# A change to a kernel

A Trainium2 kernel in raw Bass. Each change is traced through the code before it is run; then its result is given, and at the end why.

## The inputs

From the reference program:

~~~python
kernel_name = 'mk_gnn_preln_d1_gnn_r8_1a4c0d'
_drawn_inputs = setup_inputs
def setup_inputs(seed: int=0):
    np.random.seed(seed)
    _w = jnp.asarray
    def _rec_inputs():
        import jax
        import jax.numpy as jnp
        _gk = jax.random.key(seed)
        x = -0.0005121 + 1.001 * jax.random.normal(jax.random.fold_in(_gk, 1), (6250, 64), jnp.float32)
        _s = jax.random.randint(jax.random.fold_in(_gk, 2), (100000,), 0, 6250, jnp.int32)
        _d = jax.random.randint(jax.random.fold_in(_gk, 3), (100000,), 0, 6250, jnp.int32)
        _loop = jnp.arange(6250, dtype=jnp.int32)
        src = jnp.concatenate([_s, _d, _loop])
        dst = jnp.concatenate([_d, _s, _loop])
        _o = jnp.argsort(dst, stable=True)
        src = src[_o]
        dst = dst[_o]
        edge_attr_64 = -8.16379e-05 + 0.999858 * jax.random.normal(jax.random.fold_in(_gk, 12), (206250, 64), jnp.float32)
        return (x, src, dst, edge_attr_64)
    x, src, dst, edge_attr_64 = _rec_inputs()
    def _L0_gnn_setup():
        import jax, jax.numpy as jnp
        import numpy as np
        N_NODES = 6250
        N_EDGES = 200000
        HID = 64
        key = jax.random.key(seed)
        ks = jax.random.split(key, 8)
        node_feat = jax.random.normal(ks[0], (N_NODES, HID), dtype=jnp.float32)
        edge_feat = jax.random.normal(ks[1], (N_EDGES, HID), dtype=jnp.float32)
        src = jax.random.randint(ks[2], (N_EDGES,), 0, N_NODES, dtype=jnp.int32)
        dst = jax.random.randint(ks[3], (N_EDGES,), 0, N_NODES, dtype=jnp.int32)
        s1 = 1.0 / np.sqrt(HID)
        s2 = 1.0 / np.sqrt(2 * HID)
        W1 = jax.random.uniform(ks[4], (HID, 2 * HID), jnp.float32, -s1, s1)
        b1 = jax.random.uniform(ks[5], (2 * HID,), jnp.float32, -s1, s1)
        W2 = jax.random.uniform(ks[6], (2 * HID, HID), jnp.float32, -s2, s2)
        b2 = jax.random.uniform(ks[7], (HID,), jnp.float32, -s2, s2)
        return {'node_feat': node_feat, 'edge_feat': edge_feat, 'src': src, 'dst': dst, 'W1': W1, 'b1': b1, 'W2': W2, 'b2': b2}
    _L0_gnn_all = _L0_gnn_setup()
    _L0_gnn_in = {k: v for k, v in _L0_gnn_all.items() if k in ('W1', 'b1', 'W2', 'b2')}
    del _L0_gnn_all
    return {'x': x, 'src': src, 'dst': dst, 'edge_attr_64': edge_attr_64, 'L0_gnn_W1': _L0_gnn_in['W1'], 'L0_gnn_b1': _L0_gnn_in['b1'], 'L0_gnn_W2': _L0_gnn_in['W2'], 'L0_gnn_b2': _L0_gnn_in['b2']}
def setup_inputs(seed=0):
    import zlib
    import numpy as np
    out = dict(_drawn_inputs(seed))
    spreads = {}
    factors = {'L0_gnn_b1': 7.07, 'L0_gnn_b2': 3.761}
    for name, (base, spread) in spreads.items():
        noise = np.random.default_rng([zlib.crc32(name.encode()), seed]).standard_normal(out[name].shape)
        drawn = base * np.exp(spread * noise) if base else spread * noise
        out[name] = jnp.asarray(drawn.astype(out[name].dtype))
    for name, factor in factors.items():
        out[name] = (out[name] * factor).astype(out[name].dtype)
    return out
~~~

## The kernel

This version passes the check below. Parts that the changes do not touch are left out, as marked.

~~~python
import numpy as np
import concourse.bass as bass
from concourse import mybir
from contextlib import ExitStack
def build_gnn_layer(nc, x, src, dst, edge, w1, b1, w2, b2, out):
    f32, i32, bf16 = mybir.dt.float32, mybir.dt.int32, mybir.dt.bfloat16
    ALU = mybir.AluOpType
    ACT = mybir.ActivationFunctionType
    AX = mybir.AxisListType
    P = 128
    N, F = x.shape
    E = dst.shape[0]
    HID = w1.shape[1]
    EPS = 1e-5
    NT = -(-N // P)
    NLAST = N - (NT - 1) * P
    SLOTS = 64
    LAST = NT // 2
    DTS = LAST + 1
    HALF = 56
    assert NT % 2 == 1 and 2 * HALF >= NLAST and HALF % 8 == 0
    ROWP, STEP = 125, 66
    PER = E // ROWP
# ... lines 24 to 29 stand in the diff
    SLOT_EDGES = 4
    TILES_E = CK * KK
    BATCH = 32
    HI = 50
# ... lines 34 to 48 left out
    def share(number, first, last, turn):
        if not first <= turn <= last:
            return range(0)
# ... lines 52 to 57 stand in the diff
        def sb(name, shape, dt=f32):
            return ctx.enter_context(nc.sbuf_tensor(name, shape, dt))
        def ps(name, shape, dt=f32):
            return ctx.enter_context(nc.psum_tensor(name, shape, dt))
        def sem(name):
            return ctx.enter_context(nc.semaphore(name))
        x_sb = sb("x_sb", [P, NT, F])
        h_sb = sb("h_sb", [P, NT, F])
        h_parts = sb("h_parts", [P, NT, 3, F], bf16)
        counts = [sb(f"counts{b}", [P, NT, 2 * P], bf16) for b in range(2)]
        arena = [counts[b][:, :, :].rearrange("p s q -> p (s q)") for b in range(2)]
        edges = [sb(f"edges{b}", [P, CK, KK * F]) for b in range(SLOT_EDGES)]
# ... lines 70 to 92 stand in the diff
        shift_f = sb("shift_f", [P, 1])
        cnt = [sb(f"cnt{b}", [P, 2]) for b in range(2)]
        node_f = sb("node_f", [P, NT + 1])
        g2 = [sb(f"g2_{b}", [P, 2, STEP], i32) for b in range(2)]
        below = [sb(f"below{b}", [P, 2, STEP], bf16) for b in range(2)]
        ell_idx = [sb(f"ell_idx{b}", [P, 2], i32) for b in range(2)]
# ... lines 99 to 107 left out
        pad_sb = sb("pad_sb", [SLOTS, 2])
        low_row = sb("low_row", [P, 2, CK])
        win_tab = sb("win_tab", [P, 2, CK, W])
        iota_lo = sb("iota_lo", [P, P], bf16)
# ... lines 112 to 116 left out
        ones_b = sb("ones_b", [P, P], bf16)
# ... lines 118 to 122 left out
        var = sb("var", [P, NT])
        std = sb("std", [P, NT])
        rstd = sb("rstd", [P, NT])
        eps_col = sb("eps_col", [P, 1])
        w1_sb = sb("w1_sb", [2 * F, HID])
        w2_sb = sb("w2_sb", [HID, F])
        b1_col = sb("b1_col", [HID, 1])
        b2_all = sb("b2_all", [P, F])
# ... lines 131 to 138 stand in the diff
        flag_f = sb("flag_f", [1, 1])
        flag_i = sb("flag_i", [1, 1], i32)
        g_dst = sb("g_dst", [P, 1], i32)
# ... lines 142 to 154 left out
        row_ps = turn_ps[:, 208:208 + NT]
        shift_ps = turn_ps[:, 260:261]
# ... lines 157 to 172 stand in the diff
        shifted, shift_made = sem("shifted"), sem("shift_made")
        idx_made, r0_set, r0_made = sem("idx_made"), sem("r0_set"), sem("r0_made")
        ell_in = [sem("ell_in0"), sem("ell_in1")]
        matched, turned, codes_made = sem("matched"), sem("turned"), sem("codes_made")
        hots_made, counted, copied = sem("hots_made"), sem("counted"), sem("copied")
        dst_rows_in = [sem("dst_rows_in0"), sem("dst_rows_in1")]
        rel_made, rel_turned, rel_copied, e_hots = sem("rel_made"), sem("rel_turned"), sem("rel_copied"), sem("e_hots")
        edges_in = [sem(f"edges_in{b}") for b in range(SLOT_EDGES)]
        edges_done, sums_done = sem("edges_done"), sem("sums_done")
        agg_copied, hid_made, relu_made = sem("agg_copied"), sem("hid_made"), sem("relu_made")
        rows_made, rows_added = sem("rows_made"), sem("rows_added")
        rows_out = [sem("rows_out0"), sem("rows_out1")]
        far_found, worst_made, worst_turned, flag_made = (
            sem("far_found"), sem("worst_made"), sem("worst_turned"), sem("flag_made"))
        def bc(ap, shape):
            return ap.to_broadcast(shape)
# ... lines 189 to 203 stand in the diff
                    sp.dma_start(x_sb[:, lo:full, :],
                                 x[lo * P:full * P, :].rearrange("(t p) f -> p t f", p=P)).then_inc(x_in[s], 16)
                    if hi == NT:
# ... lines 207 to 221 stand in the diff
                    for c in range(0, CK, CK // 2):
                        sp.dma_start(edges[t % SLOT_EDGES][:, c:c + CK // 2, :],
                                     edge[bass.ds(first + c * CHUNK, RANGE // 2), :].rearrange(
# ... lines 225 to 229 left out
                def store_rows(f):
                    sp.wait_ge(rows_added, f + 1)
                    if f < LAST:
                        sp.dma_start(out[2 * f * P:(2 * f + 2) * P, :].rearrange("(h p) f -> p h f", p=P),
# ... lines 234 to 240 stand in the diff
                        _, firsts = nc.values_load_multi_w_load_instructions(
                            r0_i[0:1, 2 * j:2 * j + 2], engines=[mybir.EngineType.SP], min_val=0, max_val=E - RANGE,
                            skip_runtime_bounds_check_because="held to the last range of edges")
                    else:
                        firsts = [E - RANGE]
                    if j >= 2:
# ... lines 247 to 255 stand in the diff
                        store_rows(j - 2)
                store_rows(DTS - 2)
                store_rows(DTS - 1)
                sp.wait_ge(h_out, 16)
                sp.wait_ge(rows_out[0], 16 * (LAST // 2 + 1))
# ... lines 261 to 286 stand in the diff
                        act.wait_ge(hots_made, 4 * (j - 1))
                    nc.scalar.copy(codes[j % 2][:, :, :, :],
                                   bc(codes_ps.rearrange("p (c i o) -> p c i o", c=2, o=1), [P, 2, P, 2])
# ... lines 290 to 297 left out
                def copy_agg(f):
# ... lines 299 to 302 left out
                    cols = 2 * P if f < LAST else 2 * HALF
                    nc.scalar.copy(agg_sb[:, 0:cols], sum_ps[f % 2][:, 0:cols]).then_inc(agg_copied, 1)
                def relu(f):
                    act.wait_ge(hid_made, f + 1)
                    act.wait_ge(w_in, 80)
                    if f >= 1:
                        act.wait_ge(rows_made, f)
                    cols = 2 * P if f < LAST else 2 * HALF
                    nc.scalar.activation(hid_sb[:, 0:cols], hid_ps[:, 0:cols], ACT.Relu,
                                         bias=b1_col[:, 0:1]).then_inc(relu_made, 1)
                def copy_counts(j, u):
                    g = step_index(j, u)
                    act.wait_ge(counted, g + 1)
                    half = P if j < LAST else HALF
                    nc.scalar.copy(
# ... lines 318 to 335 stand in the diff
                            take_codes(j + 1)
                relu(DTS - 2)
# ... lines 338 to 340 left out
            def _(pool):
                steps = [0]
                def chain(instruction):
                    steps[0] += 1
                    instruction.then_inc(pool_step, 1)
                    pool.wait_ge(pool_step, steps[0])
# ... lines 347 to 367 left out
                def edge_tables():
                    last_shift = float(NLAST - (31 * 4 + 16))
                    nc.gpsimd.tensor_scalar(tile_base[:, :], iota_p[0:2 * CK, :], float(CK), None, ALU.is_ge)
                    nc.gpsimd.tensor_scalar(low_row[:, 0, :], low_raw[:, 0:CK], 0.0, float(P - W), ALU.max, ALU.min)
                    chain(nc.gpsimd.tensor_scalar(low_row[:, 1, :], low_raw[:, 0:CK], last_shift, 0.0, ALU.add, ALU.max))
                    nc.gpsimd.tensor_scalar(tile_base[:, :], tile_base[:, :], float(P), None, ALU.mult)
                    chain(nc.gpsimd.tensor_scalar(low_row[:, 1, :], low_row[:, 1, :], float(P - W), None, ALU.min))
                    for v in range(2):
                        last = nc.gpsimd.tensor_tensor(
                            win_tab[:, v, :, :],
                            bc(iota_w[:, :].rearrange("p (o w) -> p o w", o=1), [P, CK, W]),
                            bc(low_row[:, v, :].rearrange("p (c o) -> p c o", o=1), [P, CK, W]), ALU.add)
                    chain(last)
                    pool.sem_inc(const_made, 1)
                def gather_rows(j):
                    if j >= 2:
                        pool.wait_ge(below_made, j - 1)
                    for h in range(tiles_in(j)):
                        t = 2 * j + h
                        nc.gpsimd.indirect_dma_start(
                            out=g2[j % 2][:, h, :], out_offset=None, in_=dst.rearrange("(r e) -> r e", e=STEP),
# ... lines 389 to 394 stand in the diff
                    for h in range(n):
                        last = nc.gpsimd.tensor_scalar(below[j % 2][:, h, :], g2[j % 2][:, h, :],
                                                       node_f[:, 2 * j + h:2 * j + h + 1], None, ALU.is_lt)
                    last.then_inc(below_made, 1)
                def place_ranges(j):
                    n = tiles_in(j)
                    if j >= 2:
                        pool.wait_ge(ell_in[j % 2], 32 * (j // 2))
                    pool.wait_ge(rp_made, j + 1)
# ... lines 404 to 410 stand in the diff
                    else:
                        pool.wait_ge(shift_made, 1)
                        nc.gpsimd.tensor_copy(ell_idx[j % 2][0:HALF, 1:2], shift_f[0:HALF, :]).then_inc(idx_made, 1)
                def gather_slots(j):
                    pool.wait_ge(idx_made, j + 1 + (j == LAST))
                    if j >= 2:
                        pool.wait_ge(turned, j - 1)
                    for h in range(2):
# ... lines 419 to 425 stand in the diff
                    n = tiles_in(j)
                    pool.wait_ge(dst_rows_in[j % 2], 32 * (j // 2) + 16 * n)
                    if j >= 2:
                        pool.wait_ge(rel_turned, j - 1)
# ... lines 430 to 458 stand in the diff
                                                ALU.add).then_inc(bias_added, 1)
                make_rel(DTS - 1)
            @block.vector
            def _(dve):
                steps = [0]
                def chain(instruction):
                    steps[0] += 1
                    instruction.then_inc(dve_step, 1)
                    dve.wait_ge(dve_step, steps[0])
# ... lines 468 to 470 left out
                def subtract_mean(s):
                    at = slice(CUTS[s], CUTS[s + 1])
                    dve.wait_ge(x_in[s], 16 * x_slice_dmas(s))
                    chain(nc.vector.tensor_reduce(mean[:, at], x_sb[:, at, :], AX.X, ALU.add))
                    chain(nc.vector.tensor_scalar(mean[:, at], mean[:, at], 1.0 / F, None, ALU.mult))
                    nc.vector.tensor_tensor(h_sb[:, at, :], x_sb[:, at, :], per_node(mean, s),
                                            ALU.subtract).then_inc(mean_sub, 1)
                def variance(s):
                    at = slice(CUTS[s], CUTS[s + 1])
                    dve.wait_ge(squared, s + 1)
                    nc.vector.tensor_reduce(var[:, at], sq_sb[:, at, :], AX.X, ALU.add).then_inc(var_made, 1)
                def normalize():
                    dve.wait_ge(std_made, 1)
                    chain(nc.vector.reciprocal(rstd[:, :], std[:, :]))
                    for s in range(SLICES):
                        part = h_sb[:, CUTS[s]:CUTS[s + 1], :]
                        nc.vector.scalar_tensor_tensor(out=part, in0=part, scalar=0.0, in1=per_node(rstd, s),
                                                       op0=ALU.max, op1=ALU.mult).then_inc(h_made, 1)
                def find_rows():
                    dve.wait_ge(dst_in, 48)
# ... lines 491 to 520 stand in the diff
                    n = tiles_in(j)
# ... lines 522 to 524 left out
                def match(j):
                    dve.wait_ge(ell_in[j % 2], 32 * (j // 2 + 1))
                    if j >= 2:
                        dve.wait_ge(turned, j - 1)
                    words = ell[j % 2][:, :, :, :].rearrange("p h s w -> p (h s w)")
                    nodes, his = words.bitcast(f32)[:, 1::2], words.bitcast(bf16)[:, 1::4]
                    for h in range(2):
                        at = slice(h * SLOTS, (h + 1) * SLOTS)
                        col = 2 * j + h
                        last = nc.vector.scalar_tensor_tensor(out=hi_m[j % 2][:, at], in0=nodes[:, at],
                                                              scalar=node_f[:, col:col + 1], in1=his[:, at],
                                                              op0=ALU.not_equal, op1=ALU.add)
                    last.then_inc(matched, 1)
                def hots(j, b):
                    n = 4 * j + b
                    pairs = batch_pairs(j, b)
                    first = b * BATCH
                    dve.wait_ge(codes_made, j + 1)
                    if n >= 2:
                        dve.wait_ge(counted, batch_end(n - 2) + 1)
                    def one(out_ap, table_ap, which, width):
                        return nc.vector.tensor_tensor(
                            out_ap.rearrange("p i (a t) -> p i a t", t=2),
                            bc(table_ap.rearrange("p (o a t) -> p o a t", o=1, t=2), [P, pairs, width // 2, 2]),
                            bc(codes[j % 2][:, which, first:first + pairs, :].rearrange("p i (o t) -> p i o t", o=1),
                               [P, pairs, width // 2, 2]), ALU.is_equal)
                    one(lo_hot[n % 2][:, 0:pairs, :], iota_lo[:, :], 0, P)
                    one(hi_hot[n % 2][:, 0:pairs, :], iota_hi[:, :], 1, HI).then_inc(hots_made, 1)
                def edge_hots(m, h):
# ... lines 554 to 557 left out
                    nc.vector.tensor_tensor(
# ... lines 559 to 561 left out
                        ALU.is_equal).then_inc(e_hots, 1)
                def add_rows(f):
# ... lines 564 to 569 left out
                    nc.vector.tensor_tensor(o_sb[f % 2][:, 0:n, :],
                                            out_ps[:, 0:n * F].rearrange("p (h f) -> p h f", f=F),
                                            x_sb[:, 2 * f:2 * f + n, :], ALU.add).then_inc(rows_added, 1)
# ... lines 573 to 578 stand in the diff
                        last = nc.vector.tensor_scalar(far_c[:, v, 1, :], low_row[:, v, :], iota_p[:, 0:1], None, ALU.is_le)
                    chain(last)
                    chain(nc.vector.tensor_reduce(far_t[:, 1:5], far_c[:, :, :, :], AX.X, ALU.add))
                    nc.vector.tensor_scalar(far_t[:, 1:5:2], far_t[:, 1:5:2], -float(CHUNK), None, ALU.mult)
                    chain(nc.vector.tensor_scalar(far_t[:, 2:5:2], far_t[:, 2:5:2], float(CHUNK), None, ALU.mult))
# ... lines 584 to 597 stand in the diff
                def make_flag():
                    dve.wait_ge(worst_turned, 1)
                    chain(nc.vector.tensor_reduce(flag_f[:, :], worst_ps[0:1, :], AX.X, ALU.max))
                    chain(nc.vector.tensor_scalar(flag_f[:, :], flag_f[:, :], 0.0, 1.0, ALU.max, ALU.min))
                    nc.vector.tensor_copy(flag_i[:, :], flag_f[:, :]).then_inc(flag_made, 1)
# ... lines 603 to 624 stand in the diff
                            edge_hots(j - 1, 1)
                        if b == 1 and j + 1 < DTS:
# ... lines 627 to 641 left out
                add_rows(DTS - 1)
            @block.tensor
# ... lines 644 to 653 stand in the diff
                def turn_codes(j):
# ... lines 655 to 661 left out
                def turn_rel(j):
# ... lines 663 to 668 left out
                    for k in range(KK):
                        last = nc.tensor.transpose(rel_ps[:, k * 2 * CK:k * 2 * CK + n],
                                                   rel_rows[j % 2][0:n, k:CHUNK:KK], ident[0:n, 0:n])
                    last.then_inc(rel_turned, 1)
                def count(j, u):
# ... lines 674 to 679 left out
                    for i in range(8):
                        at = u % 4 * 8 + i
                        for h in range(2):
                            rows = slice(h * SLOTS, (h + 1) * SLOTS)
                            last = nc.tensor.matmul(count_ps[g % 2][:, h, i * NT:(i + 1) * NT],
                                                    lo_hot[n % 2][rows, at, :], hi_hot[n % 2][rows, at, 0:NT],
                                                    start=True, stop=True)
                    last.then_inc(counted, 1)
# ... lines 688 to 700 left out
                def edge_sums(m, h, tiles):
                    t = 2 * m + h
                    for i in tiles:
# ... lines 704 to 712 left out
                        if i == TILES_E - 1:
                            last.then_inc(edges_done, 1)
# ... lines 715 to 717 left out
                def hidden(f):
                    cols = 2 * P if f < LAST else 2 * HALF
# ... lines 720 to 724 left out
                def rows(f):
                    pe.wait_ge(relu_made, f + 1)
                    for h in range(tiles_in(f)):
                        n = P if f < LAST else NLAST
                        last = nc.tensor.matmul(out_ps[0:n, h * F:(h + 1) * F], hid_sb[:, h * P:h * P + n], w2_sb[:, :],
                                                start=True, stop=True)
                    last.then_inc(rows_made, 1)
                turn_codes(0)
                for j in range(DTS + 1):
                    m, f = j - 1, j - 2
                    for v in range(8):
# ... lines 736 to 738 left out
                        if f >= 0 and v == 0:
                            if f == 0:
                                pe.wait_ge(w_in, 80)
# ... lines 742 to 744 left out
                        if m >= 0:
# ... lines 746 to 752 stand in the diff
                            if v == 7:
                                last.then_inc(sums_done, 1)
# ... lines 755 to 761 left out
                        if j == LAST - 2 and v == 6:
                            pe.wait_ge(rp_made, DTS)
# ... lines 764 to 766 left out
                        if j == LAST and v == 4:
                            pe.wait_ge(r0_set, LAST)
                            pe.wait_ge(rel_copied, DTS)
# ... lines 770 to 779 left out
        g_cleared, g_in, g_gath, g_hots, g_sums, g_adds, g_cols, g_turn = [
            sem(s) for s in ("g_cleared", "g_in", "g_gathered", "g_hot_made", "g_summed", "g_added", "g_col_made", "g_turn")]
        g_hid, g_relu, g_rows, g_out_made, g_out = [
            sem(s) for s in ("g_hid_made", "g_relu_made", "g_rows_made", "g_out_made", "g_out")]
# ... lines 784 to 789 left out
        with nc.If(anew):
            with nc.Block() as block:
                @block.sync
                def _(sp):
                    def load(lo, n):
                        sp.wait_ge(g_adds, n * NT + 1)
# ... lines 796 to 908 left out
~~~

## The check

Each version is built for the chip and then run in the instruction-level simulator with its race detector on. The run must end, and the outputs must be finite and agree with the reference within bounds. A version can fail by a data race, a semaphore race, a deadlock, NaN or inf, wrong values, a read of memory that it has not written, or a refusal by the build. The simulator fills memory that was never written with NaN and refuses most reads of bytes that still belong to an earlier tile. The race detector takes semaphore waits and drains, with what follows from them, as order. Queue order serves between TensorE's matmuls and transposes, except in the row-tile case below; on another engine it does not order a compute instruction's write after an earlier compute instruction's read, whatever the distance. It also counts as data races, when nothing orders them, two engines on one PSUM bank and 32-partition quadrant, reads included; two matmuls from different row tiles of one tiling mode into one bank and quadrant; and two Pool instructions in which different Q7 cores both read or both write the same 16 partitions, the cores being counted from each operand's start partition. A wait on an engine's compute instruction covers its earlier compute instructions. Most reads of SBUF or PSUM bytes last written under another tensor's name are refused, padding included.

## Change 1, to the kernel above

~~~diff
--- before.py
+++ after.py
@@ -24,6 +24,10 @@
     PR = PER // STEP
     ROWS = ROWP * PR
     assert ROWS * STEP == E
+    PR_A = 4
+    PER_A, PER_B = PR_A * STEP, (PR - PR_A) * STEP
+    E_A = ROWP * PER_A
+    EARLY = 3
     CK, KK, W = 18, 2, 24
     CHUNK = P * KK
     RANGE = CK * CHUNK
@@ -52,6 +56,7 @@
         n, t = last - first + 1, turn - first
         return range(number * t // n, number * (t + 1) // n)
     h_dram = nc.dram_tensor("h_rows", (P * NT, F), f32, kind="Internal").ap()
+    comb_early = nc.dram_tensor("comb_early", (E_A + SLOTS, 2), i32, kind="Internal").ap()
     comb_dram = nc.dram_tensor("comb_rows", (E + SLOTS, 2), i32, kind="Internal").ap()
     ctx = ExitStack()
     with ctx:
@@ -70,23 +75,31 @@
         e_hot = [sb(f"e_hot{b}", [P, TILES_E, W]) for b in range(2)]
         lo_hot = [sb(f"lo_hot{b}", [P, BATCH, P], bf16) for b in range(2)]
         hi_hot = [sb(f"hi_hot{b}", [P, BATCH, HI], bf16) for b in range(2)]
-        dst_sb = sb("dst_sb", [ROWP, PER + 1], i32)
-        comb_sb = arena[0][0:ROWP, 0:4 * PER]
-        src_sb = arena[0][0:ROWP, 4 * PER:6 * PER].bitcast(i32)
-        a_eq = arena[0][0:ROWP, 6 * PER:6 * PER + PR * NT]
-        assert 6 * PER + PR * NT <= NT * 2 * P
+        dst_sb = sb("dst_sb", [ROWP, PER], i32)
+        dst_next = sb("dst_next", [ROWP, 2], i32)
+        comb_a = arena[0][0:ROWP, 0:4 * PER_A]
+        comb_b = arena[1][0:ROWP, 2 * NT * F:2 * NT * F + 4 * PER_B]
+        src_sb = lo_hot[1][:, :, :].rearrange("p i w -> p (i w)")[0:ROWP, 0:2 * PER].bitcast(i32)
+        a_eq = arena[0][0:ROWP, 4 * PER_A:4 * PER_A + PR * HI]
+        assert 2 * NT * F + 4 * PER_B <= NT * 2 * P and 2 * PER <= BATCH * P
         sq_sb = arena[1][:, 0:2 * NT * F].bitcast(f32).rearrange("p (t f) -> p t f", f=F)
         l_hot = arena[1][0:ROWP, 2 * NT * F:2 * NT * F + PR * P]
-        a_lt = arena[1][0:ROWP, 2 * NT * F + PR * P:2 * NT * F + PR * (P + NT)]
-        assert 2 * NT * F + PR * (P + NT) <= NT * 2 * P
+        a_lt = arena[1][0:ROWP, 2 * NT * F + PR * P:2 * NT * F + PR * (P + HI)]
+        assert 2 * NT * F + PR * (P + HI) <= NT * 2 * P
         hi_i = edges[2][:, :, :].rearrange("p c e -> p (c e)")[0:ROWP, 0:PER].bitcast(i32)
         lo_i = edges[3][:, :, :].rearrange("p c e -> p (c e)")[0:ROWP, 0:PER].bitcast(i32)
         agg = arena[0].bitcast(f32)
-        out_of_order = h_sb[0:ROWP, :, :].rearrange("p t f -> p (t f)")[:, 0:PER]
+        combs = [comb_a, comb_b]
+        comb_codes = [ap.rearrange("p (e q) -> p e q", q=4) for ap in combs]
+        comb_nodes = [ap.bitcast(f32).rearrange("p (e q) -> p e q", q=2)[:, :, 1] for ap in combs]
+        rest_sb = sq_sb
+        def tops(ap):
+            return ap[:, :, :].rearrange("p t f -> p (t f)").bitcast(bf16).rearrange("p (t f q) -> p t f q", t=NT, q=2)[:, :, :, 1]
+        out_of_order = h_sb[0:ROWP, :, :].rearrange("p t f -> p (t f)")[:, 0:PER + 1]
         first_a = sb("first_a", [ROWP, PR], i32)
         first_b = sb("first_b", [ROWP, PR], i32)
-        first_af = sb("first_af", [ROWP, PR, 1], bf16)
-        first_bf = sb("first_bf", [ROWP, PR, 1], bf16)
+        first_af = sb("first_af", [ROWP, PR, 2], bf16)
+        first_bf = sb("first_bf", [ROWP, PR, 2], bf16)
         row_i = sb("row_i", [P, NT], i32)
         row_base = sb("row_base", [P, NT])
         rp_f = sb("rp_f", [P, NT + 1])
@@ -131,8 +144,8 @@
         agg_sb = sb("agg_sb", [P, 2 * P])
         hid_sb = sb("hid_sb", [P, 2 * P])
         o_sb = [sb(f"o_sb{b}", [P, 2, F]) for b in range(2)]
-        far_w = sb("far_w", [P, 6])
-        far_t = sb("far_t", [P, 6])
+        far_w = sb("far_w", [P, 7])
+        far_t = sb("far_t", [P, 7])
         far_d = sb("far_d", [P, 3, NT])
         far_c = sb("far_c", [P, 2, 2, CK])
         worst = sb("worst", [P, 1])
@@ -157,16 +170,19 @@
         next_ps = turn_ps[:, 264:264 + NT]
         base_ps = turn_ps[:, 320:320 + NT]
         worst_ps = turn_ps[:, 376:376 + P]
-        SLICES = 2
+        SLICES = 4
         CUTS = [NT * s // SLICES for s in range(SLICES + 1)]
-        dst_in, src_in, w_in = sem("dst_in"), sem("src_in"), sem("w_in")
+        dst_in, next_in, w_in = sem("dst_in"), sem("next_in"), sem("w_in")
+        src_in = [sem("src_in0"), sem("src_in1")]
         x_zero = sem("x_zero")
         x_in = [sem(f"x_in{s}") for s in range(SLICES)]
         const_made, pool_step, dve_step = sem("const_made"), sem("pool_step"), sem("dve_step")
-        split_made, comb_made, comb_out = sem("split_made"), sem("comb_made"), sem("comb_out")
+        split_made, early_out, comb_out = sem("split_made"), sem("early_out"), sem("comb_out")
+        comb_made = [sem("comb_made0"), sem("comb_made1")]
         first_made, rows_found, rows_made_idx = sem("first_made"), sem("rows_found"), sem("rows_made_idx")
         mean_sub, squared, var_made, std_made = sem("mean_sub"), sem("squared"), sem("var_made"), sem("std_made")
         h_made, h_out, part_made, rest_made = sem("h_made"), sem("h_out"), sem("part_made"), sem("rest_made")
+        rest_in_parts = sem("rest_in_parts")
         bias_added = sem("bias_added")
         rows_in = [sem("rows_in0"), sem("rows_in1")]
         below_made, cnt_made, rp_made = sem("below_made"), sem("cnt_made"), sem("rp_made")
@@ -189,15 +205,15 @@
         with nc.Block() as block:
             def x_slice_dmas(s):
                 return (CUTS[s] < NT - 1) + (CUTS[s + 1] == NT)
+            cols = [slice(0, PER_A), slice(PER_A, PER)]
+            def chunk(ap, c):
+                return ap[0:E_A].rearrange("(p e) -> p e", p=ROWP) if c == 0 else ap[E_A:E].rearrange("(p e) -> p e", p=ROWP)
+            def comb_rows(ap):
+                return ap.rearrange("(p e) w -> p (e w)", p=ROWP)
             @block.sync
             def _(sp):
-                sp.dma_start(dst_sb[:, 0:PER], dst.rearrange("(p e) -> p e", e=PER)).then_inc(dst_in, 16)
-                with nc.allow_non_contiguous_dma(reason="the first dst of each following row"):
-                    sp.dma_start(dst_sb[0:ROWP - 1, PER:PER + 1],
-                                 dst[PER:E].rearrange("(p e) -> p e", e=PER)[:, 0:1]).then_inc(dst_in, 16)
-                sp.dma_start(dst_sb[ROWP - 1:ROWP, PER:PER + 1],
-                             dst[E - 1:E].rearrange("(p e) -> p e", e=1)).then_inc(dst_in, 16)
-                sp.dma_start(src_sb, src.rearrange("(p e) -> p e", e=PER)).then_inc(src_in, 16)
+                sp.dma_start(dst_sb[:, cols[0]], chunk(dst, 0)).then_inc(dst_in, 16)
+                sp.dma_start(dst_sb[0:64, cols[1]], chunk(dst, 1)[0:64, :]).then_inc(dst_in, 16)
                 for s in range(SLICES):
                     lo, hi = CUTS[s], CUTS[s + 1]
                     full = min(hi, NT - 1)
@@ -207,15 +223,10 @@
                         sp.wait_ge(x_zero, 1)
                         sp.dma_start(x_sb[0:NLAST, NT - 1, :], x[(NT - 1) * P:N, :]).then_inc(x_in[s], 16)
                 sp.wait_ge(const_made, 1)
+                sp.dma_start(comb_early[E_A:E_A + SLOTS, :], pad_sb[:, :].bitcast(i32)).then_inc(early_out, 16)
                 sp.dma_start(comb_dram[E:E + SLOTS, :], pad_sb[:, :].bitcast(i32)).then_inc(comb_out, 16)
-                sp.wait_ge(comb_made, 3)
-                sp.dma_start(comb_dram[0:E, :].rearrange("(p e) w -> p (e w)", p=ROWP),
-                             comb_sb.bitcast(i32)).then_inc(comb_out, 16)
-                sp.dma_start(w1_sb[0:F, :], w1[:, :]).then_inc(w_in, 16)
-                sp.dma_start(w1_sb[F:2 * F, :], w1[:, :]).then_inc(w_in, 16)
-                sp.dma_start(w2_sb[:, :], w2[:, :]).then_inc(w_in, 16)
-                sp.dma_start(b1_col[:, :], b1[:].rearrange("(p o) -> p o", o=1)).then_inc(w_in, 16)
-                sp.dma_start(b2_all[:, :], b2[:].rearrange("(o f) -> o f", o=1).to_broadcast([P, F])).then_inc(w_in, 16)
+                sp.wait_ge(comb_made[0], 3)
+                sp.dma_start(comb_rows(comb_dram[0:E_A, :]), comb_a.bitcast(i32)).then_inc(comb_out, 16)
                 def load_edges(t, first):
                     if t >= SLOT_EDGES:
                         sp.wait_ge(edges_done, t - SLOT_EDGES + 1)
@@ -234,7 +245,12 @@
                                      o_sb[f % 2][:, :, :]).then_inc(rows_out[f % 2], 16)
                     else:
                         sp.dma_start(out[2 * f * P:N, :], o_sb[f % 2][0:NLAST, 0, :]).then_inc(rows_out[f % 2], 16)
-                sp.wait_ge(comb_made, 3)
+                def load_weights():
+                    sp.dma_start(w1_sb[0:F, :], w1[:, :]).then_inc(w_in, 16)
+                    sp.dma_start(w1_sb[F:2 * F, :], w1[:, :]).then_inc(w_in, 16)
+                    sp.dma_start(w2_sb[:, :], w2[:, :]).then_inc(w_in, 16)
+                    sp.dma_start(b1_col[:, :], b1[:].rearrange("(p o) -> p o", o=1)).then_inc(w_in, 16)
+                    sp.dma_start(b2_all[:, :], b2[:].rearrange("(o f) -> o f", o=1).to_broadcast([P, F])).then_inc(w_in, 16)
                 for j in range(DTS):
                     if j < LAST:
                         sp.wait_ge(r0_made, j + 1)
@@ -247,9 +263,22 @@
                         sp.wait_ge(rel_made, j - 1)
                     for h in range(tiles_in(j)):
                         load_dst_rows(j, h, firsts[h])
+                    if j == 1:
+                        sp.wait_ge(comb_made[1], 3)
+                        sp.dma_start(comb_rows(comb_dram[E_A:E, :]), comb_b.bitcast(i32)
+                                     ).then_inc(comb_out, 16)
+                        load_weights()
                     for h in range(tiles_in(j)):
                         load_edges(2 * j + h, firsts[h])
-                    if j == 1:
+                    if j == 2:
+                        with nc.allow_non_contiguous_dma(reason="the dst that follows each row"):
+                            sp.dma_start(dst_next[:, 0:1], dst[PER_A:PER_A + E_A].rearrange("(p e) -> p e", e=PER_A)[:, 0:1]
+                                         ).then_inc(next_in, 16)
+                            sp.dma_start(dst_next[0:ROWP - 1, 1:2],
+                                         dst[E_A + PER_B:E].rearrange("(p e) -> p e", e=PER_B)[:, 0:1]).then_inc(next_in, 16)
+                        sp.dma_start(dst_next[ROWP - 1:ROWP, 1:2], dst[E - 1:E].rearrange("(p e) -> p e", e=1)
+                                     ).then_inc(next_in, 16)
+                    if j == 3:
                         sp.wait_ge(h_made, SLICES)
                         sp.dma_start(h_dram.rearrange("(t p) f -> p t f", p=P), h_sb[:, :, :]).then_inc(h_out, 16)
                     if j >= 2:
@@ -261,26 +290,37 @@
                 sp.wait_ge(rows_out[1], 16 * ((LAST + 1) // 2))
             @block.scalar
             def _(act):
-                comb4 = comb_sb.rearrange("p (e q) -> p e q", q=4)
+                act.dma_start(dst_sb[64:ROWP, cols[1]], chunk(dst, 1)[64:ROWP, :]).then_inc(dst_in, 16)
+                for c in range(2):
+                    act.dma_start(src_sb[:, cols[c]], chunk(src, c)).then_inc(src_in[c], 16)
                 act.wait_ge(dst_in, 48)
-                nc.scalar.copy(comb_sb.bitcast(f32).rearrange("p (e q) -> p e q", q=2)[:, :, 1],
-                               dst_sb[:, 0:PER]).then_inc(comb_made, 1)
-                act.wait_ge(split_made, 1)
-                nc.scalar.copy(comb4[:, :, 1], hi_i).then_inc(comb_made, 1)
-                act.wait_ge(split_made, 2)
-                nc.scalar.copy(comb4[:, :, 0], lo_i).then_inc(comb_made, 1)
+                for c in range(2):
+                    if c == 1:
+                        act.wait_ge(rows_found, 1)
+                    nc.scalar.copy(comb_nodes[c], dst_sb[:, cols[c]]).then_inc(comb_made[c], 1)
+                    if c == 0:
+                        act.wait_ge(split_made, 1)
+                        nc.scalar.copy(comb_codes[c][:, :, 1], hi_i[:, cols[c]]).then_inc(comb_made[c], 1)
+                        act.wait_ge(split_made, 2)
+                        nc.scalar.copy(comb_codes[c][:, :, 0], lo_i[:, cols[c]]).then_inc(comb_made[c], 1)
+                        act.wait_ge(comb_made[c], 3)
+                        act.dma_start(comb_rows(comb_early[0:E_A, :]), comb_a.bitcast(i32)
+                                      ).then_inc(early_out, 16)
                 for s in range(SLICES):
                     at = slice(CUTS[s], CUTS[s + 1])
                     act.wait_ge(mean_sub, s + 1)
                     nc.scalar.activation(sq_sb[:, at, :], h_sb[:, at, :], ACT.Square).then_inc(squared, 1)
-                act.wait_ge(var_made, SLICES)
-                nc.scalar.activation(std[:, :], var[:, :], ACT.Sqrt, bias=eps_col[:, 0:1],
-                                     scale=1.0 / F).then_inc(std_made, 1)
-                act.wait_ge(h_made, SLICES)
-                nc.scalar.copy(h_parts[:, :, 0, :], h_sb[:, :, :]).then_inc(part_made, 1)
+                def root():
+                    act.wait_ge(var_made, SLICES)
+                    nc.scalar.activation(std[:, :], var[:, :], ACT.Sqrt, bias=eps_col[:, 0:1],
+                                         scale=1.0 / F).then_inc(std_made, 1)
                 def take_part(part):
-                    act.wait_ge(rest_made, part)
-                    nc.scalar.copy(h_parts[:, :, part, :], sq_sb).then_inc(part_made, 1)
+                    if part == 0:
+                        act.wait_ge(h_made, SLICES)
+                        nc.scalar.copy(h_parts[:, :, 0, :], tops(h_sb)).then_inc(part_made, 1)
+                    else:
+                        act.wait_ge(rest_made, 1)
+                        nc.scalar.copy(h_parts[:, :, 1, :], tops(rest_sb)).then_inc(part_made, 1)
                 def take_codes(j):
                     act.wait_ge(turned, j + 1)
                     if j >= 2:
@@ -318,18 +358,24 @@
                         counts[j % 2][:, :, 0:2 * half].rearrange("p s (h i) -> p h s i", h=2)[:, :, :, 8 * u:8 * u + 8],
                         count_ps[g % 2][:, :, 0:8 * NT].rearrange("p h (i s) -> p h s i", s=NT)).then_inc(copied, 1)
                 take_codes(0)
+                root()
                 for j in range(DTS + 1):
                     f = j - 2
                     if f >= 0:
                         copy_agg(f)
+                    if j == 0:
+                        act.wait_ge(comb_out, 32)
+                    if j == 1:
+                        act.wait_ge(rest_in_parts, 1)
+                        act.wait_ge(comb_out, 48)
                     for u in range(steps_of(j) if j < DTS else 0):
                         copy_counts(j, u)
                         if u == 1 and f >= 0:
                             relu(f)
                         if j == 0 and u == 3:
+                            take_part(0)
+                        if j == 0 and u == 11:
                             take_part(1)
-                        if j == 0 and u == 10:
-                            take_part(2)
                         if u == min(7, steps_of(j) - 1):
                             take_rel(j)
                         if u == 9 and j + 1 < DTS:
@@ -389,6 +435,8 @@
                             in_offset=bass.IndirectOffsetOnAxis(ap=row_i[:, t:t + 1], axis=0)).then_inc(rows_in[j % 2], 16)
                 def find_below(j):
                     n = tiles_in(j)
+                    if j < EARLY:
+                        return
                     pool.wait_ge(rows_in[j % 2], 32 * (j // 2) + 16 * n)
                     if j >= 2:
                         pool.wait_ge(cnt_made, j - 1)
@@ -404,7 +452,8 @@
                     if j < LAST:
                         nc.gpsimd.tensor_scalar(r0_f[0:1, 2 * j:2 * j + n], rp_f[0:1, 2 * j:2 * j + n],
                                                 float(E - RANGE), None, ALU.min).then_inc(r0_set, 1)
-                    nc.gpsimd.tensor_copy(ell_idx[j % 2][:, 0:n], rp_f[:, 2 * j:2 * j + n]).then_inc(idx_made, 1)
+                    nc.gpsimd.tensor_scalar(ell_idx[j % 2][:, 0:n], rp_f[:, 2 * j:2 * j + n],
+                                            float(E_A if j < EARLY else E), None, ALU.min).then_inc(idx_made, 1)
                     if j < LAST:
                         pool.wait_ge(r0_set, j + 1)
                         nc.gpsimd.tensor_copy(r0_i[0:1, 2 * j:2 * j + n], r0_f[0:1, 2 * j:2 * j + n]).then_inc(r0_made, 1)
@@ -419,7 +468,7 @@
                         rows = HALF if j == LAST and h == 1 else P
                         nc.gpsimd.indirect_dma_start(
                             out=ell[j % 2][0:rows, h, :, :].rearrange("p s w -> p (s w)"), out_offset=None,
-                            in_=comb_dram[:, :],
+                            in_=(comb_early if j < EARLY else comb_dram)[:, :],
                             in_offset=bass.IndirectOffsetOnAxis(ap=ell_idx[j % 2][0:rows, h:h + 1], axis=0)
                         ).then_inc(ell_in[j % 2], 16)
                 def make_rel(j):
@@ -430,29 +479,38 @@
                     nc.gpsimd.tensor_scalar(rel_rows[j % 2][0:n * CK, :], dst_rows[j % 2][0:n * CK, :],
                                             float(2 * j * P), tile_base[0:n * CK, 0:1],
                                             ALU.subtract, ALU.subtract).then_inc(rel_made, 1)
-                def rest_of_h(part):
-                    whole = h_sb[:, :, :] if part == 0 else sq_sb
-                    pool.wait_ge(part_made, part + 1)
-                    if part:
-                        pool.wait_ge(rest_made, part)
-                    nc.gpsimd.tensor_tensor(sq_sb, whole, h_parts[:, :, part, :], ALU.subtract).then_inc(rest_made, 1)
+                def rests_of_h():
+                    pool.wait_ge(h_made, SLICES)
+                    nc.gpsimd.tensor_tensor(rest_sb, h_sb[:, :, :], tops(h_sb), ALU.subtract).then_inc(rest_made, 1)
+                    pool.wait_ge(rest_made, 1)
+                    nc.gpsimd.tensor_tensor(h_parts[:, :, 2, :], rest_sb, tops(rest_sb), ALU.subtract
+                                            ).then_inc(rest_in_parts, 1)
+                def cast_split():
+                    pool.wait_ge(split_made, 3)
+                    nc.gpsimd.tensor_copy(comb_codes[1][:, :, 1], hi_i[:, cols[1]]).then_inc(comb_made[1], 1)
+                    pool.wait_ge(split_made, 4)
+                    nc.gpsimd.tensor_copy(comb_codes[1][:, :, 0], lo_i[:, cols[1]]).then_inc(comb_made[1], 1)
+                edge_tables()
                 pool.wait_ge(rows_made_idx, 1)
                 gather_rows(0)
                 for j in range(DTS):
-                    if j + 1 < DTS:
+                    if j == 1:
+                        cast_split()
+                    if j + 1 < DTS and j + 1 != 2:
                         gather_rows(j + 1)
                     find_below(j)
                     place_ranges(j)
                     if j == 0:
-                        pool.wait_ge(comb_out, 32)
+                        pool.wait_ge(early_out, 32)
+                    if j == EARLY:
+                        pool.wait_ge(comb_out, 48)
                     gather_slots(j)
-                    if j == 0:
-                        edge_tables()
-                    if j < 2:
-                        rest_of_h(j)
                     if j >= 1:
                         make_rel(j - 1)
-                    if j == 2:
+                    if j == 1:
+                        rests_of_h()
+                        gather_rows(2)
+                    if j == 3:
                         pool.wait_ge(w_in, 80)
                         nc.gpsimd.tensor_tensor(x_sb[:, :, :], x_sb[:, :, :],
                                                 bc(b2_all[:, :].rearrange("p (o f) -> p o f", o=1), [P, NT, F]),
@@ -491,30 +549,40 @@
                     firsts = dst_sb[:, 0:PER:STEP]
                     nc.vector.tensor_scalar(first_a[:, :], firsts, 7, None, ALU.logical_shift_right)
                     chain(nc.vector.tensor_scalar(first_b[:, :], firsts, P - 1, None, ALU.bitwise_and))
-                    nc.vector.tensor_copy(first_af[:, :, 0], first_a[:, :])
-                    chain(nc.vector.tensor_copy(first_bf[:, :, 0], first_b[:, :]))
+                    for values, source in ((first_af, first_a), (first_bf, first_b)):
+                        last = nc.vector.tensor_copy(values[:, :, :],
+                                                     bc(source[:, :].rearrange("p (k o) -> p k o", o=1), [ROWP, PR, 2]))
+                    chain(last)
                     dve.wait_ge(const_made, 1)
                     def against(out_ap, table_ap, values, width, op):
                         return nc.vector.tensor_tensor(
-                            out_ap.rearrange("p (k w) -> p k w", w=width),
-                            bc(table_ap.rearrange("p (o w) -> p o w", o=1), [ROWP, PR, width]),
-                            bc(values[:, :, :], [ROWP, PR, width]), op)
+                            out_ap.rearrange("p (k w t) -> p k w t", w=width // 2, t=2),
+                            bc(table_ap.rearrange("p (o w t) -> p o w t", o=1, t=2), [ROWP, PR, width // 2, 2]),
+                            bc(values[:, :, :].rearrange("p k (o t) -> p k o t", o=1), [ROWP, PR, width // 2, 2]), op)
                     against(l_hot, iota_lo[0:ROWP, :], first_bf, P, ALU.is_gt)
-                    against(a_eq, iota_lo[0:ROWP, 0:NT], first_af, NT, ALU.is_equal)
-                    against(a_lt, iota_lo[0:ROWP, 0:NT], first_af, NT, ALU.is_gt).then_inc(first_made, 1)
-                def split_src():
-                    dve.wait_ge(src_in, 16)
-                    nc.vector.tensor_scalar(hi_i, src_sb, 7, 1, ALU.logical_shift_right,
+                    against(a_eq, iota_lo[0:ROWP, 0:HI], first_af, HI, ALU.is_equal)
+                    against(a_lt, iota_lo[0:ROWP, 0:HI], first_af, HI, ALU.is_gt).then_inc(first_made, 1)
+                def split_src(c):
+                    dve.wait_ge(src_in[c], 16)
+                    nc.vector.tensor_scalar(hi_i[:, cols[c]], src_sb[:, cols[c]], 7, 1, ALU.logical_shift_right,
                                             ALU.logical_shift_left).then_inc(split_made, 1)
-                    nc.vector.tensor_scalar(lo_i, src_sb, P - 1, None, ALU.bitwise_and).then_inc(split_made, 1)
+                    nc.vector.tensor_scalar(lo_i[:, cols[c]], src_sb[:, cols[c]], P - 1, None,
+                                            ALU.bitwise_and).then_inc(split_made, 1)
                 def take_rows():
                     dve.wait_ge(rows_found, 1)
                     chain(nc.vector.tensor_scalar(row_base[:, :], row_ps, -1.0, 0.0, ALU.add, ALU.max))
                     nc.vector.tensor_copy(row_i[:, :], row_base[:, :]).then_inc(rows_made_idx, 1)
                     dve.wait_ge(rows_made_idx, 1)
                     chain(nc.vector.tensor_scalar(row_base[:, :], row_base[:, :], float(STEP), None, ALU.mult))
+                def find_below(j):
+                    dve.wait_ge(rows_in[j % 2], 32 * (j // 2 + 1))
+                    nc.vector.tensor_tensor(below[j % 2][:, :, :], g2[j % 2][:, :, :],
+                                            bc(node_f[:, 2 * j:2 * j + 2].rearrange("p (h o) -> p h o", o=1), [P, 2, STEP]),
+                                            ALU.is_lt).then_inc(below_made, 1)
                 def count_below(j):
                     n = tiles_in(j)
+                    if j < EARLY:
+                        find_below(j)
                     dve.wait_ge(below_made, j + 1)
                     nc.vector.tensor_reduce(cnt[j % 2][:, 0:n], below[j % 2][:, 0:n, :], AX.X, ALU.add).then_inc(cnt_made, 1)
                 def set_pointers(j):
@@ -573,6 +641,7 @@
                 def limits():
                     nc.vector.memset(far_t[:, 0:1], float(SLOTS))
                     nc.vector.memset(far_t[:, 5:6], 0.0)
+                    nc.vector.memset(far_t[:, 6:7], float(E_A - SLOTS))
                     for v in range(2):
                         nc.vector.tensor_scalar(far_c[:, v, 0, :], low_row[:, v, :], float(W - 1), iota_p[:, 0:1],
                                                 ALU.add, ALU.is_lt)
@@ -584,14 +653,18 @@
                 def how_far():
                     dve.wait_ge(far_found, 1)
                     dve.wait_ge(h_out, 16)
+                    dve.wait_ge(next_in, 48)
                     nc.vector.memset(far_w[:, :], 0.0)
-                    chain(nc.vector.tensor_tensor(out_of_order, dst_sb[:, 0:PER], dst_sb[:, 1:PER + 1], ALU.is_gt))
+                    nc.vector.tensor_tensor(out_of_order[:, 0:PER - 1], dst_sb[:, 0:PER - 1], dst_sb[:, 1:PER], ALU.is_gt)
+                    chain(nc.vector.tensor_tensor(out_of_order[:, PER - 1:PER + 1], dst_sb[:, PER_A - 1:PER:PER_B],
+                                                  dst_next[:, :], ALU.is_gt))
                     nc.vector.tensor_reduce(far_w[0:ROWP, 5:6], out_of_order, AX.X, ALU.max)
                     nc.vector.tensor_tensor(far_d[:, 0, :], next_ps, rp_f[:, 0:NT], ALU.subtract)
                     chain(nc.vector.tensor_tensor(far_d[:, 1, :], base_ps, rp_f[:, 0:NT], ALU.subtract))
                     chain(nc.vector.tensor_tensor(far_d[:, 2, :], far_d[:, 0, :], far_d[:, 1, :], ALU.subtract))
                     nc.vector.tensor_reduce(far_w[:, 0:1], far_d[:, 0, :], AX.X, ALU.max)
                     nc.vector.tensor_reduce(far_w[:, 1:3], far_d[:, 1:3, 0:NT - 1], AX.X, ALU.max)
+                    nc.vector.tensor_copy(far_w[:, 6:7], base_ps[:, 2 * EARLY:2 * EARLY + 1])
                     chain(nc.vector.tensor_copy(far_w[:, 3:5], far_d[:, 1:3, NT - 1]))
                     chain(nc.vector.tensor_tensor(far_w[:, :], far_w[:, :], far_t[:, :], ALU.subtract))
                     nc.vector.tensor_reduce(worst[:, :], far_w[:, :], AX.X, ALU.max).then_inc(worst_made, 1)
@@ -603,22 +676,26 @@
                 nc.vector.memset(x_sb[:, NT - 1, :], 0.0).then_inc(x_zero, 1)
                 nc.vector.memset(eps_col[:, :], EPS)
                 find_rows()
-                split_src()
+                split_src(0)
                 take_rows()
-                for s in range(SLICES):
-                    subtract_mean(s)
+                subtract_mean(0)
                 count_below(0)
                 set_pointers(0)
+                for s in range(1, SLICES):
+                    subtract_mean(s)
+                match(0)
                 for s in range(SLICES):
                     variance(s)
-                normalize()
+                split_src(1)
                 count_below(1)
                 set_pointers(1)
-                match(0)
+                hots(0, 0)
+                normalize()
                 dve.wait_ge(const_made, 3)
                 for j in range(DTS):
                     for b in range(batches_of(j)):
-                        hots(j, b)
+                        if j > 0 or b > 0:
+                            hots(j, b)
                         if b == 0 and j >= 1:
                             edge_hots(j - 1, 0)
                         if b == 1 and j >= 1:
@@ -644,10 +721,10 @@
             def _(pe):
                 pe.wait_ge(first_made, 1)
                 for k in range(PR):
-                    nc.tensor.matmul(row_ps, l_hot[:, k * P:(k + 1) * P], a_eq[:, k * NT:(k + 1) * NT],
+                    nc.tensor.matmul(row_ps, l_hot[:, k * P:(k + 1) * P], a_eq[:, k * HI:k * HI + NT],
                                      start=(k == 0), stop=False, skip_group_check=True)
                 for k in range(PR):
-                    last = nc.tensor.matmul(row_ps, ones_b[0:ROWP, :], a_lt[:, k * NT:(k + 1) * NT],
+                    last = nc.tensor.matmul(row_ps, ones_b[0:ROWP, :], a_lt[:, k * HI:k * HI + NT],
                                             start=False, stop=(k == PR - 1), skip_group_check=True)
                 last.then_inc(rows_found, 1)
                 pe.wait_ge(const_made, 2)
@@ -746,7 +823,8 @@
                             if v == 0:
                                 pe.wait_ge(copied, step_index(m, 0) + steps_of(m))
                                 if m == 0:
-                                    pe.wait_ge(part_made, 3)
+                                    pe.wait_ge(part_made, 2)
+                                    pe.wait_ge(rest_in_parts, 1)
                                 if m >= 2:
                                     pe.wait_ge(agg_copied, m - 1)
                             last = sums(m, share(NT, 0, 7, v))
~~~

### Trace

1. The hunks in order.
- Constants: `PR_A`=4, `PER_A`=264, `PER_B`=1386, `E_A`=33000, `EARLY`=3.
- DRAM `comb_early` is added.
- `dst_sb` loses a column and `dst_next` is new. `comb_a` sits in arena[0], `comb_b` in arena[1], `src_sb` in lo_hot[1]. `a_eq` and `a_lt` widen to `HI`.
- `far_w` and `far_t` become 7 wide.
- `SLICES` becomes 4. Semaphores `next_in`, `src_in[2]`, `early_out`, `comb_made[2]` and `rest_in_parts` are new.
- sync: dst loads split, the comb stores move, weights load at j==1, `dst_next` at j==2, h at j==3.
- scalar: loads, comb copies per chunk, `take_part` by top halves, new waits on `comb_out`.
- Pool: early `find_below` returns, index clamp, `comb_early` gathers, `rests_of_h`, `cast_split`, moved `edge_tables`.
- vector: `against` in pairs, split by chunk, `find_below`, `how_far`, new opening order.
- tensor: the `HI` pitch, and waits on `part_made` 2 and `rest_in_parts`.

2. Edge layout. N=6250, NT=49, E=206250, PER=1650, PR=25. Chunk 0 places edge p*264+e, chunk 1 places 33000+p*1386+e. Are `dst_sb[:, 0:PER:STEP]` still the firsts of 66-edge rows? 264, 1386 and 33000 are multiples of 66, so the same 3125 values appear, permuted. The matmuls only count them, so `row_ps` is unchanged. `dst_in` gets three increments of 16, and both readers wait for 48.

3. Views. `a_eq` occupies 1056..2306 of arena[0]. In arena[1], `l_hot` is 6272..9472, `a_lt` 9472..10722 and `comb_b` 6272..11816 of 12544. `comb_b` overlaps the operands of the row matmuls. The scalar copy has `act.wait_ge(rows_found, 1)`; Pool's casts wait for `split_made` 3, which vector raises after its `rows_found` wait in `take_rows`. Those overwrites are ordered.

4. `src_sb` lies in lo_hot[1]. `hots(0, 0)` writes lo_hot[0]; `hots(0, 1)` writes lo_hot[1], after `split_src(1)` has read it. In between, `chain(nc.vector.reciprocal(...))` in `normalize` waits on a later vector instruction, which covers the read. `hi_i` and `lo_i` in edges[2] and edges[3] are overwritten by t=2,3 at j==1, after `sp.wait_ge(comb_made[1], 3)`; chunk 0's readers are covered by `comb_made[0]` 3.

5. Could the opening deadlock? Vector reaches `match(0)`, needing `ell_in[0]` 32. Pool gathers after `early_out` 32, from the pad (sync) and `comb_a` (scalar, after `split_made` 2). Vector has done `split_src(0)` by then. `variance` needs `squared`; scalar needs `mean_sub`, issued before `match(0)`. `hots(0, 0)` needs `codes_made` 1; scalar reaches `take_codes(0)` after its squares. `root()` needs `var_made` 4, already raised. Pool's `cast_split` needs `split_made` 4, raised before `hots(0, 0)`. Nothing circular appears.

6. `below_made` now has two incrementing engines. Can Pool's fourth increment precede vector's third? At j=2 Pool waits for `rp_made` 3 in `place_ranges(2)`, which follows `count_below(2)`; its own increment comes at j=3. Ordered. For `rows_in[0]`, `gather_rows(2)` waits for `below_made` 1, after vector's wait for 32.

7. Early gathers: tiles 0 to 5 are nodes 0..767, about 25344 edges. The index is clamped to `E_A`, and 33000+64 rows exist. `far_w[:, 6:7]` compares the base of tile 6 with 32936, so it does not force the fallback. `out_of_order` columns 263 and 1649 meet `dst_next`, written by three DMAs and awaited at 48.

8. Truncated parts: the top half of h, the top half of the remainder, then the rest in bf16; that carries 24 bits. `copy_counts(1, 0)` overwrites `rest_sb`, which scalar's `take_part(1)` read at u==11. Pool's reads are covered by the `rest_in_parts` wait. For scalar's own read, the `count` body is left out in part; if it waits on `copied` for its double PSUM buffer, the read is covered.

9. Now `comb_out`. Increments, all DMAs issued by sync: the pad `comb_dram[E:E + SLOTS, :]` (16), `comb_a` to `comb_dram[0:E_A, :]` (16), and at j==1 `comb_b` to `comb_dram[E_A:E, :]` (16). Waits: scalar at j==0 `act.wait_ge(comb_out, 32)`, scalar at j==1 for 48, Pool at `EARLY` for 48. The two waits for 48 need all three. The wait for 32 is meant for pad plus `comb_a`, since `copy_counts(0, 0)` then overwrites arena[0], which the `comb_a` DMA reads. Can the third DMA supply part of 32?

10. What gates `comb_b`? Sync passes `r0_made` 2, loads dst rows, then `sp.wait_ge(comb_made[1], 3)`. The three increments are scalar's `comb_nodes[1]` copy, before its loop, and Pool's two casts, after `split_made` 3 and 4. Vector raises these after `match(0)`, whose chain leads back to `early_out` 32, not to `comb_out`. `r0_made` 2 comes from Pool's `place_ranges(1)`, fed by `set_pointers(1)`; vector issues that ahead of `hots(0, 0)`, so no count of step 0 is needed. No printed line makes sync, Pool or vector wait on `comb_out`, or on anything scalar does after its wait for 32, before `comb_b` is issued.

11. Does the sync queue order them? The Trainium skill's DMA page says completion is not FIFO per issuing engine, and warns that DMAs in flight sharing one semaphore can let a wait pass on the later one's engine increments. So pad plus `comb_b` can meet 32 with `comb_a` unfinished, and `copy_counts(0, 0)` may then write bytes that DMA is still reading. The early store of `comb_a` uses another semaphore and does not cover the second store. The finding stands: different increments can meet this wait.

12. Remaining places. Weights now load at j==1; relu, PE and Pool wait for `w_in` 80. `h_out` at j==3 is awaited in `how_far`; PE's part waits precede `far_found`. Operands are SBUF for Pool, and the `base_ps` read is on vector. SBUF growth is a few hundred bytes per partition. None of these fails on printed lines.

13. Weighing: layout, values and progress close. The shared `comb_out` with the partial wait for 32 does not; it exists on every schedule as an unordered increment, and the resulting arena[0] overwrite is its consequence. The forecast is a semaphore race; a data race on arena[0] is the next possible label.

Verdict before the run: it fails with a semaphore race (chance of passing: 17 in 100).

### Result

The version failed with a semaphore race.

~~~text
SemaphoreRace: SP (I-114) increments semaphore 115:comb_out from 32 to 48 and is not ordered after Activation (I-1093)'s wait for it >= 32, which can be met by SP (I-62) (incremented it to 16), SP (I-64) (incremented it to 32) and also by SP (I-64) (incremented it to 32) and this update: on hardware the wait may pass after either.
~~~

## Trying a fix

Steps 9 to 11 found this fault: Activation I-1093 is the wait for 32, I-62 the pad, I-64 the `comb_a` store, I-114 the `comb_b` store. I-114 must follow both counted completions; one sync wait before it supplies that, and keeps both waits for 48.

~~~diff
--- before.py
+++ after.py
@@ -265,4 +265,5 @@
                         load_dst_rows(j, h, firsts[h])
                     if j == 1:
+                        sp.wait_ge(comb_out, 32)
                         sp.wait_ge(comb_made[1], 3)
                         sp.dma_start(comb_rows(comb_dram[E_A:E, :]), comb_b.bitcast(i32)
~~~

With the wait, `comb_b` is issued only once the pad and `comb_a` have fully landed, so its 16 can no longer stand in for theirs. Both counted stores precede it on sync and need nothing later, so no cycle arises; no memory or semaphore is added. The remaining risk is a hidden second fault, such as scalar's `take_part(1)` read of `rest_sb` before `copy_counts(1, 0)`, whose cover likely lies in left-out lines. Chance of passing: 84 in 100.

The patched version passed the check.

The run confirms that the added `sp.wait_ge(comb_out, 32)` ends the reported race; it shows nothing of a chip, where the patched version was not run. The patch cures the fault. It gives up one overlap: at `j == 1` sync cannot issue the `comb_b` store, the weights or that turn's edges before the `comb_a` store lands. The guess about scalar's `take_part(1)` read was not tested alone. The try's "must follow both counted completions" is stricter than the rule, which would also allow I-114 to be ordered after scalar's wait.

## Why change 1 failed

For a wait for at least a count, an increment that it did not count is safe when ordered after the wait, or after the increments that it counted. The rule behind the message also rests on the Trainium skill's DMA page: the engine completions of two DMAs in flight can fill one count. Before the change 32 was the full total of `comb_out`, and Pool waited for it ahead of the gathers that `copy_counts(0, 0)` depends on.

Results on a chip could be harmed (not run): `copy_counts(0, 0)` writes arena[0], where `comb_a` lies, while its store to `comb_dram` may still be reading it.

The trace in hindsight. The forecast before the first run was right. Steps 9 to 11 decided it.

Step 11 pairs the pad with `comb_b`; the message names another pair, `comb_a` (I-64) with `comb_b` (I-114). The missing order is the same.

Step 7 misnames a tensor: columns 263 and 1649 are those of `dst_sb`, compared with `dst_next`, and the results go to columns 1649 and 1650 of `out_of_order`. Step 12's SBUF growth is about 112 bytes per partition by the printed shapes, not a few hundred. Neither slip bears on the verdict. Recounted: 125*264 = 33000, 125*1386 = 173250, together 206250; `a_eq` 1056 to 2306; `l_hot` 6272 to 9472; `a_lt` to 10722; `comb_b` to 11816 of 12544.

Step 8 left scalar's `take_part(1)` read resting on the partly unprinted `count` body; step 12 closed its places briefly. The patched version keeps those lines, so its pass answers these doubts for the simulator only. The data race ranked second in step 13 would follow from this wait; the message does not report it, and the patched version removes the wait's ambiguity.

To carry over. When several DMAs increment one semaphore, as the parts of a split DMA store do here, check each wait below the final total: every increment that the wait does not count must be ordered after that wait or after the increments it counts, or go to another semaphore.
